# A change to a kernel

A Trainium2 kernel in Tile for eight cores. Each change is traced through the code before it is run; then its result is given, and at the end why.

## The inputs

From the reference program:

~~~python
kernel_name = 'mk_macaron_d1_jaxref_r4_f051a0'
~~~

The reference program's inputs, by name, type and shape, before any split over the cores:

~~~text
L0_attn_x: bfloat16 [1, 2048, 512]
L0_attn_wq: bfloat16 [512, 512]
L0_attn_wk: bfloat16 [512, 128]
L0_attn_wv: bfloat16 [512, 128]
L0_attn_wo: bfloat16 [512, 512]
L0_ffn_router_w: bfloat16 [8, 512]
L0_ffn_w1: bfloat16 [8, 512, 256]
L0_ffn_w2: bfloat16 [8, 512, 256]
L0_ffn_w3: bfloat16 [8, 256, 512]
~~~

## The kernel

This version passes the check below.

~~~python
import math
import ml_dtypes
import numpy as np
from concourse import bass, mybir
F = mybir.dt.float32
B = mybir.dt.bfloat16
AF = mybir.ActivationFunctionType
AL = mybir.AluOpType
ENG = mybir.EngineType
T, D, QH, KVH, HD, G = 2048, 512, 16, 4, 32, 4
NE, DFF = 8, 256
NC_ = 8
TOK = T // NC_
P = 128
GROUPS = [list(range(8))]
EPS = 1e-5
SAFE = 60.0
def input_shard_spec():
    return {}
def _tables():
    freqs = 1.0 / 10000.0 ** (np.arange(0, HD, 2, dtype=np.float32) / HD)
    t = np.arange(T, dtype=np.float32)
    ang = t[:, None] * freqs[None, :]
    cos = np.tile(np.cos(ang), (1, 2))
    sin = np.tile(np.sin(ang), (1, 2))
    cs = np.zeros((NC_, P, 2 * TOK + 17), np.float32)
    for c in range(NC_):
        tok = 8 * np.arange(TOK) + c
        cs[c, :, :TOK] = np.tile(cos[tok].T, (4, 1))
        cs[c, :, TOK:2 * TOK] = np.tile(sin[tok].T, (4, 1))
        p = np.arange(P)
        tk = 8 * (p % 16) + p // 16
        tq = 8 * np.arange(16) + c
        cs[c, :, 2 * TOK:-1] = (tk[:, None] <= tq[None, :])
        cs[c, :, -1] = c
    rot = np.zeros((P, 2 * P + 4), np.float32)
    rot[:, :P] = np.eye(P)
    for g in range(4):
        for d in range(16):
            rot[g * 32 + d + 16, P + g * 32 + d] = -1.0
            rot[g * 32 + d, P + g * 32 + d + 16] = 1.0
        rot[g * 32:g * 32 + 32, 2 * P + g] = 1.0
    bf = ml_dtypes.bfloat16
    return cs.astype(bf), rot.astype(bf)
def kernel(tc, ins, outs):
    nc = tc.nc
    out = outs[0]
    x = ins["L0_attn_x"]
    cs_np, rot_np = _tables()
    cs_d = nc.inline_tensor(cs_np, name="rope_mask_tables")
    rot_d = nc.inline_tensor(rot_np, name="rot_ident")
    pid = nc.sync.partition_id()
    from contextlib import ExitStack
    with ExitStack() as es:
        cst = es.enter_context(tc.sbuf_pool(name="cst", bufs=1))
        wk_ = es.enter_context(tc.sbuf_pool(name="wrk", bufs=2))
        gd = es.enter_context(tc.sbuf_pool(name="gd", bufs=1))
        ps = es.enter_context(tc.psum_pool(name="ps", bufs=1))
        xr = x[0].rearrange("(j r) d -> r j d", r=NC_)
        xin = [cst.tile([P, D], B, name=f"xin{t}") for t in range(2)]
        w1 = [cst.tile([P, 4, DFF], B, name=f"w1_{e}") for e in range(NE)]
        w2 = [cst.tile([P, 4, DFF], B, name=f"w2_{e}") for e in range(NE)]
        w3 = [cst.tile([P, 2, D], B, name=f"w3_{e}") for e in range(NE)]
        src = [(w1, "L0_ffn_w1"), (w2, "L0_ffn_w2"), (w3, "L0_ffn_w3")]
        def load_w(eng, i, e):
            tl, nm = src[i]
            eng.dma_start(out=tl[e][:], in_=ins[nm][e].rearrange("(k p) f -> p k f", p=P))
        ri = cst.tile([P, 2 * P + 4], B, name="ri")
        rw = cst.tile([NE, D], B, name="rw")
        load_w(nc.scalar, 0, 0)
        nc.scalar.dma_start(out=ri[:], in_=rot_d[:, :])
        nc.scalar.dma_start(out=rw[:], in_=ins["L0_ffn_router_w"][:, :])
        for t in range(2):
            nc.sync.dma_start(out=xin[t][:], in_=xr[bass.ds(pid, 1), t * P:(t + 1) * P, :].rearrange("o p d -> (o p) d"))
        load_w(nc.sync, 1, 0)
        load_w(nc.sync, 2, 0)
        for e in range(1, NE):
            for i in range(3):
                load_w(nc.sync, i, e)
        wk = cst.tile([P, 4, P], B, name="wk")
        nc.sync.dma_start(out=wk[:], in_=ins["L0_attn_wk"].rearrange("(p k) f -> p k f", p=P))
        wv = cst.tile([P, 4, P], B, name="wv")
        nc.sync.dma_start(out=wv[:], in_=ins["L0_attn_wv"].rearrange("(p k) f -> p k f", p=P))
        cs = cst.tile([P, 2 * TOK + 17], B, name="cs")
        nc.sync.dma_start(out=cs[:], in_=cs_d[bass.ds(pid, 1), :, :].rearrange("o p d -> (o p) d"))
        wq = cst.tile([P, 4, D], B, name="wq")
        nc.sync.dma_start(out=wq[:], in_=ins["L0_attn_wq"].rearrange("(p k) f -> p k f", p=P))
        wo = cst.tile([P, 4, D], B, name="wo")
        nc.sync.dma_start(out=wo[:], in_=ins["L0_attn_wo"].rearrange("(k p) f -> p k f", p=P))
        es.enter_context(tc.manual_schedule(engines={ENG.PE, ENG.Activation, ENG.DVE, ENG.Pool}))
        ident = ri[:, 0:P]
        rotm = ri[:, P:2 * P]
        gsum = ri[:, 2 * P:]
        mtile = lambda name, shape=(P, 512), dt=F: ps.tile(list(shape), dt, name=name, tag="m", bufs=2)
        nhalf = cst.tile([P, 1], F, name="nhalf")
        nc.gpsimd.memset(nhalf[:], -0.5)
        t8 = []
        for t in range(2):
            q_ = cst.tile([P, 8], F, name=f"t8_{t}")
            nc.vector.memset(q_[:], 3.0e38)
            t8.append(q_)
        warm = cst.tile([P, D], B, name="warm")
        nc.vector.memset(warm[:], 0.0)
        def keep_warm(n):
            wps = mtile("wps")
            for i in range(n):
                nc.tensor.matmul(wps[:], warm[:, 0:P], warm, start=True, stop=True)
        keep_warm(11)
        KTa = cst.tile([P, 2, 8, NC_, 16], B, name="KT")
        KT = [KTa[:, t] for t in range(2)]
        VW = KVH * (HD + 1) + KVH
        VAa = cst.tile([P, 2, 8, VW], B, name="VA")
        VA = [VAa[:, t] for t in range(2)]
        ev = [cst.tile([P, 2, NC_, 256], B, name=f"ev{t}") for t in range(2)]
        cc = es.enter_context(tc.collective(
            replica_groups=GROUPS, shared_outs=[a[:] for a in [KTa, VAa] + ev], sems=6))
        scopy, vcopy, pcopy = nc.scalar.copy, nc.vector.tensor_copy, nc.gpsimd.tensor_copy
        class Norm:
            def __init__(self, src):
                self.src = src
                self.mv = wk_.tile([P, 2], F, name="mv", tag="mv")
                self.ve = wk_.tile([P, 1], F, name="ve", tag="ve")
            def bn(self):
                self.st = wk_.tile([P, 6], F, name="st", tag="st")
                nc.vector.bn_stats(self.st[:], self.src)
                return self
            def aggr(self):
                nc.vector.bn_aggr(self.mv[:], self.st[:])
                nc.vector.tensor_scalar_add(self.ve[:], self.mv[:, 1:2], EPS)
                return self
            def stats(self):
                return self.bn().aggr()
            def rstd(self):
                self.rs = wk_.tile([P, 1], F, name="rs", tag="rs")
                nc.gpsimd.tensor_tensor(self.rs[:], self.ve[:], nhalf[:], op=AL.pow)
                return self
            def scale(self):
                self.xn = wk_.tile([P, D], B, name="xn", tag="xn")
                nc.vector.tensor_scalar(self.xn[:], self.src, self.mv[:, 0:1], self.rs[:], op0=AL.subtract, op1=AL.mult)
                return self
        def transpose_to(dst, xn, eng, eng2=None, strided=False):
            tp = mtile("tp", (P, 4, P), B)
            for k in range(4):
                nc.tensor.transpose(tp[:, k, :], xn[:, k::4] if strided else xn[:, k * P:(k + 1) * P], ident)
            if eng2:
                eng(dst[:, 0:2], tp[:, 0:2])
                eng2(dst[:, 2:4], tp[:, 2:4])
            else:
                eng(dst, tp[:])
        def router_logits(t, xnT):
            lg = mtile("lg", (P, NE))
            for k in range(4):
                nc.tensor.matmul(lg[:], xnT[:, k, :], rwT[:, k, :], start=(k == 0), stop=(k == 3))
            l = wk_.tile([P, NE], F, name="l", tag="l")
            nc.vector.tensor_copy(l[:], lg[:])
            return l
        def router_weights(t, l):
            m8 = wk_.tile([P, 8], F, name="m8", tag="m8")
            nc.vector.max(m8[:], l[:])
            mid = wk_.tile([P, 1], F, name="mid", tag="mid")
            nc.vector.tensor_scalar(mid[:], m8[:, 0:1], m8[:, 1:2], -0.5, op0=AL.add, op1=AL.mult)
            th = wk_.tile([P, NE], F, name="th", tag="th")
            nc.scalar.activation(th[:], l[:], AF.Tanh, bias=mid[:], scale=1.0)
            nc.vector.tensor_copy(t8[t][:, 0:2], m8[:, 0:2])
            r = wk_.tile([P, NE], F, name="r", tag="r")
            nc.vector.match_replace(r[:], t8[t][:], l[:], -3.0e38)
            sel = wk_.tile([P, NE], F, name="sel", tag="sel")
            nc.vector.tensor_tensor(sel[:], r[:], l[:], op=AL.not_equal)
            c0 = wk_.tile([P, NE], F, name="c0", tag="c0")
            nc.vector.scalar_tensor_tensor(c0[:], th[:], 1.0, sel[:], op0=AL.add, op1=AL.mult)
            c = wk_.tile([P, NE], B, name="c", tag="c")
            nc.vector.tensor_scalar(c[:], c0[:], 0.25, None, op0=AL.mult)
            return c
        def router_bcast(c, cb, eng, eng2=None):
            for h in range(2):
                cp = mtile("cp", (P, 4, P))
                for e in range(4):
                    nc.tensor.matmul(cp[:, e, :], c[:, 4 * h + e:4 * h + e + 1].to_broadcast([P, P]), ident, start=True, stop=True)
                (eng2 if h and eng2 else eng)(cb[:, 4 * h:4 * h + 4, :], cp[:])
        done = {}
        class Expert:
            def __init__(self, e, xnT, cb, tag):
                n = self.n = P
                self.e, self.xnT, self.cb = e, xnT, cb
                if len(tag) == 2:
                    self.gv = [ps.tile([P, 2, n], F, name="gv", tag=k, bufs=2)[:] for k in tag]
                else:
                    gv = ps.tile([P, 2, 2, n], F, name="gv", tag=tag, bufs=2)
                    self.gv = [gv[:, i] for i in range(2)]
            def mms(self, i, w):
                for f in range(2):
                    for k in range(4):
                        nc.tensor.matmul(self.gv[i][:, f, :], w[:, k, f * P:(f + 1) * P], self.xnT[:, k, :], start=(k == 0), stop=(k == 3))
            def mm(self, i):
                self.mms(i, (w1, w2)[i][self.e])
                return self
            def project(self):
                return self.mm(0).mm(1).silu()
            def silu(self):
                return self.tanh().gate()
            def tanh(self):
                self.th = wk_.tile([P, 2, self.n], F, name="fth", tag="fth", bufs=3)
                nc.scalar.activation(self.th[:], self.gv[0], AF.Tanh, scale=0.5)
                return self
            def gate(self):
                self.u = wk_.tile([P, 2, self.n], B, name="fu", tag="fu", bufs=4)
                nc.vector.scalar_tensor_tensor(self.u[:], self.th[:], 1.0, self.gv[0], op0=AL.add, op1=AL.mult)
                return self
            def combine(self):
                n = self.n
                uc = wk_.tile([P, 2, n], B, name="fuc", tag="fuc", bufs=3)
                nc.vector.tensor_mul(uc[:], self.u[:], self.cb.unsqueeze(1).to_broadcast([P, 2, n]))
                self.h = wk_.tile([P, 2, n], B, name="fh", tag="fh", bufs=12)
                nc.vector.scalar_tensor_tensor(self.h[:], uc[:], 0.5, self.gv[1], op0=AL.mult, op1=AL.mult)
                return self
            def all(self):
                return self.project().combine()
            def down(self, accs):
                e, i = self.e, done.setdefault(id(accs), [0, accs])
                n = D // len(accs)
                for q, a in enumerate(accs):
                    self.down_part(a, slice(q * n, q * n + n), i[0])
                i[0] += 1
            def down_part(self, a, c, i):
                for f in range(2):
                    nc.tensor.matmul(a, self.h[:, f, :], w3[self.e][:, f, c], start=(i == 0 and f == 0), stop=(i == NE - 1 and f == 1))
        def ptile(name, tag, bufs=2):
            return ps.tile([P, D], F, name=name, tag=tag, bufs=bufs)
        xnTj = [cst.tile([P, 4, P], B, name=f"xnTj{t}") for t in range(2)]
        cbj = [cst.tile([P, NE, P], B, name=f"cbj{t}") for t in range(2)]
        def ffn1(e, t, tag="s"):
            return Expert(e, xnTj[t][:], cbj[t][:, e, :], tag)
        n0, n1 = [Norm(xin[t][:]) for t in range(2)]
        n0.stats().rstd()
        n1.bn()
        n0.scale()
        n1.aggr().rstd()
        rwT = cst.tile([P, 4, NE], B, name="rwT")
        rps = mtile("rps", (P, 4, NE), B)
        for k in range(4):
            nc.tensor.transpose(rps[:, k, :], rw[:, k * P:(k + 1) * P], ri[0:NE, 0:NE])
        nc.scalar.copy(rwT[:], rps[:])
        transpose_to(xnTj[0][:], n0.xn, vcopy)
        n1.scale()
        l0 = router_logits(0, xnTj[0][:])
        c0 = router_weights(0, l0)
        queue = [ffn1(0, 0).mm(0)]
        transpose_to(xnTj[1][:], n1.xn, scopy)
        queue[0].mm(1).silu()
        queue.append(ffn1(1, 0).project())
        router_bcast(c0, cbj[0][:], vcopy, scopy)
        queue.append(ffn1(2, 0, "o").mm(0).mm(1))
        pd = []
        for kb in range(8):
            t_ = cst.tile([P, 4, 4, P], B, name=f"pd{kb}")
            if kb:
                nc.gpsimd.memset(t_[:, :, :, 0:16 * kb], 0.0)
            pd.append(t_)
        vb = [cst.tile([P, VW], B, name=f"vb{t}") for t in range(2)]
        vbh = [vb[t][:, 0:KVH * (HD + 1)].rearrange("p (g d) -> p g d", g=4) for t in range(2)]
        for t in range(2):
            nc.gpsimd.memset(vb[t][:], 1.0)
        one4 = cst.tile([4, P], B, name="one4")
        nc.gpsimd.memset(one4[:], 1.0)
        qza = cst.tile([P, 2, 4, 4, P], B, name="qz")
        qz = [qza[:, t] for t in range(2)]
        for t in range(2):
            nc.gpsimd.memset(qz[t], 0.0)
        x1 = [cst.tile([P, D], F, name=f"x1_{t}") for t in range(2)]
        xnT2 = [cst.tile([P, 4, P], B, name=f"xnT2_{t}") for t in range(2)]
        for ex in queue[:2]:
            ex.combine()
        queue[2].silu().combine()
        queue.append(ffn1(3, 0, "m").all())
        c1 = router_weights(1, router_logits(1, xnTj[1][:]))
        b0 = ffn1(0, 1, "o").project()
        acc1 = [[ptile(f"acc1{t}", "o")[:]] for t in range(2)]
        queue.append(ffn1(4, 0).all())
        queue.pop(0).down(acc1[0])
        queue.append(ffn1(5, 0).all())
        queue.pop(0).down(acc1[0])
        router_bcast(c1, cbj[1][:], scopy)
        queue.pop(0).down(acc1[0])
        bq = [b0.combine()]
        queue.pop(0).down(acc1[0])
        for e in range(6, NE):
            queue.append(ffn1(e, 0).all())
            queue.pop(0).down(acc1[0])
        bq.append(ffn1(1, 1).all())
        def ffn1_b(e, tag="s"):
            bq.append(ffn1(e, 1, tag).all())
            bq.pop(0).down(acc1[1])
        while queue:
            queue.pop(0).down(acc1[0])
        nc.vector.tensor_add(x1[0][:], acc1[0][0], xin[0][:])
        nA = Norm(x1[0][:]).stats().rstd().scale()
        wkr = cst.tile([P, 4, KVH, 2, HD // 2], B, name="wkr")
        wkv = wk[:].rearrange("p k (g i d) -> p k g i d", g=4, i=2)
        for k in range(4):
            nc.gpsimd.tensor_scalar_mul(wkr[:, k, :, 0, :], wkv[:, k, :, 1, :], -1.0)
            nc.gpsimd.tensor_copy(wkr[:, k, :, 1, :], wkv[:, k, :, 0, :])
        ffn1_b(2)
        ffn1_b(3, "m")
        wqp = cst.tile([P, 4, 4, KVH, HD], B, name="wqp")
        for k in range(4):
            (scopy if k < 2 else nc.gpsimd.tensor_copy)(wqp[:, k, :, :, :], wq[:, k, :].rearrange("p (g h d) -> p h g d", g=4, h=4))
        kT = [cst.tile([P, P], B, name=f"kT{t}") for t in range(2)]
        qT = [cst.tile([P, 4, P], B, name=f"qT{t}") for t in range(2)]
        def cos_sin(t):
            return cs[:, t * P:(t + 1) * P], cs[:, TOK + t * P:TOK + (t + 1) * P]
        def kv(t):
            X = xnT2[t]
            cosb, sinb = cos_sin(t)
            pk = ps.tile([P, 3, P], F, name="pk", tag="m", bufs=2)
            for i in range(3):
                for k in range(4):
                    if i == 2:
                        nc.tensor.matmul(pk[:, 2, :], X[:, k, :], wv[:, k, :], start=(k == 0), stop=(k == 3))
                    else:
                        w = wk[:, k, :] if i == 0 else wkr[:, k].rearrange("p g i d -> p (g i d)")
                        nc.tensor.matmul(pk[:, i, :], w, X[:, k, :], start=(k == 0), stop=(k == 3))
            ka = wk_.tile([P, P], F, name="ka", tag="ka")
            kb_ = wk_.tile([P, P], F, name="kb", tag="kb")
            nc.scalar.copy(vbh[t][:, :, 0:HD], pk[:, 2, :].rearrange("p (g d) -> p g d", g=4))
            nc.vector.tensor_mul(ka[:], pk[:, 0, :], cosb)
            nc.vector.tensor_mul(kb_[:], pk[:, 1, :], sinb)
            nc.vector.tensor_add(kT[t][:], ka[:], kb_[:])
            box["n"] = cc.remote_dma_broadcast_einops(KT[t], kT[t][:], remote_sem=cc.sems[t], repeat="R p (k j) -> S p k R j", sizes={"k": 8})
            nc.vector.tensor_mul(k2[t][:], kT[t][:], kT[t][:])
        k2 = [cst.tile([P, P], B, name=f"k2_{t}") for t in range(2)]
        box = {}
        def v_send(t, eng):
            nps = mtile("nps", (P, 4))
            nc.tensor.matmul(nps[:], k2[t][:], gsum, start=True, stop=True)
            eng(vb[t][:, KVH * (HD + 1):], nps[:])
            n = box["n"] + cc.remote_dma_broadcast_einops(VA[t], vb[t][:], remote_sem=cc.sems[t], repeat="R (k j) f -> S (R j) k f", sizes={"k": 8})
            cc.wait_inc(cc.sems[t], n, acquire=[KT[t], VA[t]])
        def q_proj_part(t, pq, hs):
            for h in hs:
                for k in range(4):
                    nc.tensor.matmul(pq[:, h, :], wqp[:, k, h].rearrange("p g d -> p (g d)"), xnT2[t][:, k, :], start=(k == 0), stop=(k == 3))
        def q_copy(pq, eng):
            qb = wk_.tile([P, 4, P], B, name="qb", tag="qb", bufs=1)
            eng(qb[:], pq[:])
            return qb
        def q_proj(t, eng):
            pq = ps.tile([P, 4, P], F, name="pq", tag="m", bufs=2)
            q_proj_part(t, pq, range(4))
            return q_copy(pq, eng)
        def q_cos(t, qb, eng):
            a = wk_.tile([P, 4, P], B, name="ra", tag="ra", bufs=1)
            eng.tensor_mul(a[:], qb[:], cos_sin(t)[0].unsqueeze(1).to_broadcast([P, 4, P]))
            return a
        def q_rope(t, qb, a):
            sinb = cos_sin(t)[1]
            pr = ps.tile([P, 4, P], F, name="pr", tag="m", bufs=2)
            nc.tensor.matmul(pr[:], rotm, qb[:], start=True, stop=True)
            b_ = wk_.tile([P, 4, P], B, name="rb", tag="rb", bufs=1)
            nc.vector.tensor_mul(b_[:], pr[:], sinb.unsqueeze(1).to_broadcast([P, 4, P]))
            nc.vector.tensor_add(qT[t][:], a[:], b_[:])
        def q_spread(t, engs):
            for g in range(4):
                rows = slice(32 * g, 32 * g + 32)
                engs[g](qz[t][rows, g], qT[t][rows])
        qm = cst.tile([4, 2], F, name="qm")
        dg4 = cst.tile([4, 2, 4], B, name="dg4")
        qg = cst.tile([P, 2, KVH], F, name="qg")
        sb = cst.tile([P, 24], F, name="sb")
        fx = cst.tile([P, 24], F, name="fx")
        mx = cst.tile([P, 2], B, name="mx")
        safe = cst.tile([1, 2], mybir.dt.int32, name="safe")
        q2 = xnTj
        def q_squares(t, qb, eng):
            eng.tensor_mul(q2[t][:], qb[:], qb[:])
        def q_max(t):
            nq = mtile("nq", (4, D))
            nc.tensor.matmul(nq[:], gsum, q2[t][:], start=True, stop=True)
            nc.vector.tensor_reduce(qm[:, t:t + 1], nq[:], axis=mybir.AxisListType.X, op=AL.max)
            nc.vector.tensor_scalar(dg4[:, t], ident[0:4, 0:4], qm[:, t:t + 1], None, op0=AL.mult)
        def q_bcast(t):
            qp = mtile("qp", (P, 4))
            nc.tensor.matmul(qp[:], one4[:], dg4[:, t], start=True, stop=True)
            nc.vector.tensor_copy(qg[:, t], qp[:])
        def key_bounds(c, k, t):
            pr = wk_.tile([P, 8, KVH], F, name="kpr", tag="kpr")
            nc.vector.tensor_mul(pr[:], VA[k][:, :, KVH * (HD + 1):], qg[:, t].unsqueeze(1).to_broadcast([P, 8, KVH]))
            nc.vector.tensor_reduce(sb[:, c], pr[:], axis=mybir.AxisListType.X, op=AL.max)
            nc.vector.tensor_scalar(fx[:, c], sb[:, c], SAFE * SAFE * HD, 1.0 / math.sqrt(HD), op0=AL.is_le, op1=AL.mult)
        def bound_max(t):
            nc.vector.tensor_reduce(mx[:, t:t + 1], sb[:, 8 * t:8 + 16 * t], axis=mybir.AxisListType.X, op=AL.max)
        def bound(t):
            mp = mtile("mp", (1, P), B)
            nc.tensor.transpose(mp[:], mx[:, t:t + 1], ident)
            m2 = wk_.tile([1, 1], F, name="m2", tag="m2")
            nc.vector.tensor_reduce(m2[:], mp[:], axis=mybir.AxisListType.X, op=AL.max)
            nc.vector.tensor_scalar(safe[:, t:t + 1], m2[:], SAFE * SAFE * HD, None, op0=AL.is_le)
        def guard(t):
            ok = nc.values_load(safe[0:1, t:t + 1], min_val=0, max_val=1)
            with tc.If(ok < 1):
                guarded(t)
        def guarded(t):
            f1 = lambda name, n=1: gd.tile([P, n], F, name=name)
            ws = wk_.tile([P, 1024], F, name="gw", tag="pt", bufs=4)
            io, ss, thr = ws[:, 0:512], ws[:, 512:1024], f1("thr", 4)
            m, m1, rd, oa = f1("gm"), f1("gm1"), f1("grd"), f1("goa", HD + 1)
            neg, pp, pT = [pd[i][:].rearrange("p g h n -> p (g h n)")[:, 0:512] for i in (1, 2, 3)]
            nc.gpsimd.iota(io, pattern=[[128, 4], [1, 8], [8, 16]], base=0, channel_multiplier=-8, allow_small_or_imprecise_dtypes=True)
            nc.gpsimd.iota(thr[:], pattern=[[-512, 4]], base=8 * P * t, channel_multiplier=0, allow_small_or_imprecise_dtypes=True)
            cf = f1("cf")
            nc.gpsimd.tensor_copy(cf[:], cs[:, 2 * TOK + 16:2 * TOK + 17])
            nc.vector.tensor_scalar(thr[:], thr[:], cf[:], None, op0=AL.add)
            ktf = KTa[:].rearrange("p t k r j -> p (t k r j)")
            vaf = VAa[:].rearrange("p t k f -> p (t k f)")
            qzf = qz[t].rearrange("p g h n -> p (g h n)")
            with tc.For_i(0, QH) as i:
                def scores(ch):
                    sp = mtile("gs")
                    nc.tensor.matmul(sp[:], qzf[:, bass.ds(i * P, P)], ktf[:, bass.ds(ch * 512, 512)], start=True, stop=True)
                    nc.vector.tensor_scalar(neg, io, thr[:, bass.ds(ch, 1)], -1e30, op0=AL.is_gt, op1=AL.mult)
                    nc.vector.scalar_tensor_tensor(ss, sp[:], 1.0 / math.sqrt(HD), neg, op0=AL.mult, op1=AL.add)
                nc.vector.memset(m[:], -3e38)
                nc.vector.memset(oa[:], 0.0)
                with tc.For_i(0, 2 + 2 * t) as ch:
                    scores(ch)
                    nc.vector.tensor_reduce(m1[:], ss, axis=mybir.AxisListType.X, op=AL.max)
                    nc.vector.tensor_tensor(m[:], m[:], m1[:], op=AL.max)
                nc.vector.tensor_scalar_mul(m[:], m[:], -1.0)
                with tc.For_i(0, 2 + 2 * t) as ch:
                    scores(ch)
                    nc.scalar.activation(pp, ss, AF.Exp, bias=m[:], scale=1.0)
                    tp = mtile("gt", (P, 4, P), B)
                    for k in range(4):
                        nc.tensor.transpose(tp[:, k, :], pp[:, k * P:k * P + P], ident)
                    nc.vector.tensor_copy(pT.rearrange("p (k n) -> p k n", k=4), tp[:])
                    op = mtile("go", (P, HD + 1))
                    for k in range(4):
                        nc.tensor.matmul(op[:], pT[:, k * P:k * P + P], vaf[:, bass.ds(ch * (4 * VW) + k * VW + (i // G) * (HD + 1), HD + 1)], start=(k == 0), stop=(k == 3))
                    nc.vector.tensor_add(oa[:], oa[:], op[:])
                nc.vector.reciprocal(rd[:], oa[:, HD:HD + 1])
                nc.vector.tensor_scalar(osb[t][:, bass.ds(i * HD, HD)], oa[:, 0:HD], rd[:], None, op0=AL.mult)
            if t == 0:
                for p_ in pd[1:4]:
                    nc.vector.memset(p_[:], 0.0)
        b4 = ffn1(4, 1).mm(0)
        transpose_to(xnT2[0][:], nA.xn, scopy, strided=True)
        b4.mm(1).tanh()
        bq.pop(0).down(acc1[1])
        kv(0)
        qb = q_proj(0, scopy)
        v_send(0, vcopy)
        qa = q_cos(0, qb, nc.gpsimd)
        nc.scalar.activation(q2[0][:], qb[:], AF.Square)
        bq.append(b4.gate().combine())
        b5 = ffn1(5, 1).mm(0).mm(1).tanh()
        q_rope(0, qb, qa)
        q_max(0)
        q_spread(0, [vcopy, scopy, pcopy, pcopy])
        bq.pop(0).down(acc1[1])
        b6 = ffn1(6, 1, "o").mm(0).mm(1).tanh()
        q_bcast(0)
        key_bounds(slice(0, 8), 0, 0)
        bound_max(0)
        bq.pop(0).down(acc1[1])
        bq.append(b5.gate().combine())
        bq.append(b6.gate().combine())
        mask = cs[:, 2 * TOK:2 * TOK + 16]
        osb = [cst.tile([P, D], B, name=f"osb{t}") for t in range(2)]
        x2 = [cst.tile([P, D], F, name=f"x2_{t}") for t in range(2)]
        xnT3 = [cst.tile([P, 4, P], B, name=f"xnT3_{t}") for t in range(2)]
        cb2 = [cst.tile([P, NE, P], B, name=f"cb2_{t}") for t in range(2)]
        class Attention:
            def __init__(self, t, order, extra):
                self.t, self.extra = t, extra
                self.pieces = [(kb, gs) for kb in order for gs in ([range(4)] if kb - 8 * t >= 4 else [range(2), range(2, 4)])]
                self.first, self.last = order[0], order[-1]
                self.left = len(self.pieces)
                self.pts = {}
                self.o = None
            def scores(self, kb, gs):
                t = self.t
                diag = kb >= 8 * t
                if kb not in self.pts:
                    self.pts[kb] = pd[kb - 8 * t] if diag else wk_.tile([P, 4, 4, P], B, name="pt", tag="pt", bufs=4)
                pt = self.pts[kb]
                lo = max(0, 16 * (kb - 8 * t))
                n = P - lo
                kt = KT[kb // 8][:, kb % 8, :, :].rearrange("p r j -> p (r j)")
                sp = ps.tile([P, len(gs), 1024 // len(gs)], F, name="sc", tag="s", bufs=2)
                s = sp[:, :, 0:4 * n].rearrange("p g (h j) -> p g h j", h=4)
                for i, g in enumerate(gs):
                    if diag:
                        nc.tensor.matmul(s[:, i], kt, qz[t][:, g, :, lo:P], start=True, stop=True)
                    else:
                        rows = slice(32 * g, 32 * g + 32)
                        nc.tensor.matmul(s[:, i], kt[rows], qT[t][rows, :, lo:P], start=True, stop=True, tile_position=(32 * g, 0))
                g0, g1 = gs[0], gs[-1] + 1
                nc.scalar.activation(pt[:, g0:g1, :, lo:P], s, AF.Exp, scale=fx[:, 8 * t + kb:8 * t + kb + 1])
                if diag:
                    dg = pt[:, g0:g1, :, lo:lo + 16].rearrange("p g h j -> p (g h) j")
                    nc.gpsimd.tensor_mul(dg, dg, mask.unsqueeze(1).to_broadcast([P, 4 * len(gs), 16]))
            def pv(self, kb, gs):
                if self.o is None:
                    self.ob = [ps.tile([P, D], F, name=f"o{i}", tag="o", bufs=2) for i in range(2)]
                    self.o = [a[:, 0:8 * (HD + 1)].rearrange("p (h d) -> p h d", h=8) for a in self.ob]
                pt = self.pts[kb]
                for g in gs:
                    gp = g // 2
                    start = kb == self.first and g % 2 == 0
                    for h in range(4):
                        nc.tensor.matmul(self.o[gp][:, 4 * (g % 2) + h, :], pt[:, g, h, :], VA[kb // 8][:, kb % 8, g * (HD + 1):(g + 1) * (HD + 1)],
                                         start=(start and h == 0), stop=(kb == self.last), skip_group_check=True)
                self.left -= 1
                if self.left == 0:
                    for i in range(2):
                        rd = wk_.tile([P, 8, 1], F, name="rd", tag="rd")
                        nc.vector.reciprocal(rd[:], self.o[i][:, :, HD:HD + 1])
                        nc.vector.tensor_mul(osb[self.t][:, 256 * i:256 * i + 256].rearrange("p (h d) -> p h d", h=8), self.o[i][:, :, 0:HD], rd[:].to_broadcast([P, 8, HD]))
            def warm(self, gp, n):
                for _ in range(n):
                    nc.tensor.matmul(self.ob[gp][:, 8 * (HD + 1):D], warm[:, 0:P], warm[:, 8 * (HD + 1):D],
                                     start=False, stop=False, skip_group_check=True)
        def attention(parts):
            wait = []
            for at in parts:
                for n, (kb, gs) in enumerate(at.pieces):
                    at.scores(kb, gs)
                    wait.append((at, kb, gs))
                    last = None
                    while len(wait) > 3 or (at is not wait[0][0] and len(wait) > 1):
                        last = wait.pop(0)
                        last[0].pv(*last[1:])
                    k = at.extra(n)
                    if k and last and last[0].left:
                        last[0].warm(last[2][-1] // 2, k)
            for at, kb, gs in wait:
                at.pv(kb, gs)
        def out_proj(t, eng, eng2=None):
            oT = wk_.tile([P, 4, P], B, name="oT", tag="oT")
            transpose_to(oT[:], osb[t], eng, eng2)
            return oT
        def out_proj2(t, oT, ks):
            if 0 in ks:
                box["po"] = mtile("po")
            for k in ks:
                nc.tensor.matmul(box["po"][:], oT[:, k, :], wo[:, k, :], start=(k == 0), stop=(k == 3))
        def out_proj3(t):
            nc.vector.tensor_add(x2[t][:], box["po"][:], x1[t][:])
            return Norm(x2[t][:])
        def extra_a(n):
            if n == 0:
                box["b7"] = ffn1(7, 1, "m").mm(0).mm(1).tanh()
                bq.pop(0).down(acc1[1])
            elif n == 1:
                bq.append(box["b7"].gate().combine())
                bq.pop(0).down(acc1[1])
            elif n == 2:
                bq.pop(0).down(acc1[1])
                nc.vector.tensor_add(x1[1][:], acc1[1][0], xin[1][:])
                box["n"] = Norm(x1[1][:]).stats().rstd()
            elif n == 3:
                box["n"].scale()
            elif n == 5:
                bound(0)
            elif n == 6:
                transpose_to(xnT2[1][:], box["n"].xn, vcopy, strided=True)
            elif n == 7:
                kv(1)
                box["pq"] = ps.tile([P, 4, P], F, name="pq", tag="m", bufs=2)
                q_proj_part(1, box["pq"], (0, 1))
            elif n == 8:
                q_proj_part(1, box["pq"], (2, 3))
                box["qb"] = q_copy(box["pq"], scopy)
                nc.scalar.activation(q2[1][:], box["qb"][:], AF.Square)
                box["qa"] = q_cos(1, box["qb"], nc.vector)
            elif n == 9:
                v_send(1, vcopy)
                q_rope(1, box["qb"], box["qa"])
            elif n == 10:
                q_max(1)
            elif n == 11:
                q_bcast(1)
                key_bounds(slice(8, 16), 0, 1)
                q_spread(1, [vcopy] * 4)
            return 0
        x1h = [cst.tile([P, D], B, name=f"x1h{q}") for q in range(2)]
        ha = []
        def ffn2_a(e, tag="m"):
            return Expert(e, xnT3[0][:], cb2[0][:, e, :], tag)
        def extra_b(n):
            if n == 0:
                guard(0)
            elif n == 1:
                key_bounds(slice(16, 24), 1, 1)
                bound_max(1)
            elif n == 2:
                box["oT"] = out_proj(0, vcopy)
            elif n == 3:
                out_proj2(0, box["oT"], range(4))
                box["n"] = out_proj3(0).stats().rstd()
            elif n == 4:
                bound(1)
                box["n"].scale()
                return 1
            elif n == 7:
                transpose_to(xnT3[0][:], box["n"].xn, vcopy)
            elif n == 8:
                box["l"] = router_logits(0, xnT3[0][:])
                box["c"] = router_weights(0, box["l"])
            elif n == 11:
                router_bcast(box["c"], cb2[0][:], vcopy)
            if 12 <= n < 28:
                if n % 2 == 0:
                    ha.append(ffn2_a(n // 2 - 6).mm(0))
                else:
                    ha[-1].mm(1).silu().combine()
            if n == 16:
                nc.vector.tensor_copy(x1h[0][:], x1[1][:])
                nc.vector.tensor_sub(x1h[1][:], x1[1][:], x1h[0][:])
            return 0
        at_b = Attention(1, [0, 8, 15, 9, 14, 10, 13, 11, 12] + list(range(1, 8)), extra_b)
        attention([Attention(0, [7, 0, 1, 2, 3, 4, 5, 6], extra_a), at_b])
        yb = [cst.tile([P, D], B, name=f"yb{t}") for t in range(2)]
        ov = out[0].rearrange("(t p r) d -> t p r d", t=2, r=NC_)
        def finish(t, acc, h, sem):
            c = slice(256 * h, 256 * h + 256)
            nc.vector.tensor_add(yb[t][:, c], acc, x2[t][:, c])
            n = cc.remote_dma_broadcast_einops(ev[t][:, h], yb[t][:, c], remote_sem=cc.sems[sem], repeat="R p f -> S p R f")
            cc.wait_inc(cc.sems[sem], n, acquire=[ev[t][:, h]])
            nc.sync.dma_start(out=ov[t][:, :, c], in_=ev[t][:, h])
        guard(1)
        accA = [ptile("accA", "s")[:]]
        po = ptile("po", "s")
        for q in range(2):
            nc.tensor.matmul(po[:], ident, x1h[q][:], start=(q == 0), stop=False)
        for e in range(2):
            ha[e].down(accA)
        oT = wk_.tile([P, 4, P], B, name="oT", tag="oT")
        transpose_to(oT[:], osb[1], vcopy)
        ha[2].down(accA)
        for k in range(4):
            nc.tensor.matmul(po[:], oT[:, k, :], wo[:, k, :], start=False, stop=(k == 3))
        nB = Norm(po[:]).stats().rstd().scale()
        nc.scalar.copy(x2[1][:], po[:])
        for e in range(3, NE):
            ha[e].down(accA)
        transpose_to(xnT3[1][:], nB.xn, vcopy)
        def ffn2_b(e):
            return Expert(e, xnT3[1][:], cb2[1][:, e, :], {2: "s", 3: "m", 6: "s", 7: "om"}.get(e, "o"))
        cB = router_weights(1, router_logits(1, xnT3[1][:]))
        hb = []
        for h in range(2):
            hb.append(ffn2_b(h).project())
            finish(0, accA[0][:, 256 * h:256 * h + 256], h, 2 + h)
        accB = [ps.tile([P, 256], F, name="accB0", tag="s", bufs=2)[:]]
        router_bcast(cB, cb2[1][:], scopy)
        hb.append(ffn2_b(2).mm(0).mm(1).tanh())
        for h in range(2):
            hb[h].combine()
        hb[2].gate().combine()
        hb.append(ffn2_b(3).all())
        accB.append(ps.tile([P, 256], F, name="accB1", tag="m", bufs=2)[:])
        hb[0].down(accB)
        for e in range(4, NE - 1):
            hb.append(ffn2_b(e).all())
            hb[e - 3].down(accB)
        ex = ffn2_b(NE - 1).mm(0).silu().mm(1).combine()
        for e in range(NE - 4, NE - 1):
            hb[e].down(accB)
        for h in range(2):
            ex.down_part(accB[h], slice(256 * h, 256 * h + 256), NE - 1)
            finish(1, accB[h], h, 4 + h)
~~~

## The check

Each version is built for the chip and then run in the instruction-level simulator with its race detector on. The run must end, and the outputs must be finite and agree with the reference within bounds. A version can fail by a data race, a semaphore race, a deadlock, NaN or inf, wrong values, a read of memory that it has not written, or a refusal by the build. The simulator fills memory that was never written with NaN and refuses most reads of bytes that still belong to an earlier tile. Tile gives a tile its slot at its first write; tiles of one tag take their slots in the order in which the code first writes them, while other ready work may be reordered; a deadlock over slots is found when the kernel is built.

## Change 1, to the kernel above

~~~diff
--- before.py
+++ after.py
@@ -310,7 +310,6 @@
             return cs[:, t * P:(t + 1) * P], cs[:, TOK + t * P:TOK + (t + 1) * P]
         def kv(t):
             X = xnT2[t]
-            cosb, sinb = cos_sin(t)
             pk = ps.tile([P, 3, P], F, name="pk", tag="m", bufs=2)
             for i in range(3):
                 for k in range(4):
@@ -319,6 +318,9 @@
                     else:
                         w = wk[:, k, :] if i == 0 else wkr[:, k].rearrange("p g i d -> p (g i d)")
                         nc.tensor.matmul(pk[:, i, :], w, X[:, k, :], start=(k == 0), stop=(k == 3))
+            return pk
+        def kv_send(t, pk):
+            cosb, sinb = cos_sin(t)
             ka = wk_.tile([P, P], F, name="ka", tag="ka")
             kb_ = wk_.tile([P, P], F, name="kb", tag="kb")
             nc.scalar.copy(vbh[t][:, :, 0:HD], pk[:, 2, :].rearrange("p (g d) -> p g d", g=4))
@@ -445,7 +447,7 @@
         transpose_to(xnT2[0][:], nA.xn, scopy, strided=True)
         b4.mm(1).tanh()
         bq.pop(0).down(acc1[1])
-        kv(0)
+        kv_send(0, kv(0))
         qb = q_proj(0, scopy)
         v_send(0, vcopy)
         qa = q_cos(0, qb, nc.gpsimd)
@@ -526,7 +528,7 @@
                     at.scores(kb, gs)
                     wait.append((at, kb, gs))
                     last = None
-                    while len(wait) > 3 or (at is not wait[0][0] and len(wait) > 1):
+                    while len(wait) > (4 if at is parts[0] and n == 3 else 3) or (at is not wait[0][0] and len(wait) > 1):
                         last = wait.pop(0)
                         last[0].pv(*last[1:])
                     k = at.extra(n)
@@ -547,38 +549,35 @@
             nc.vector.tensor_add(x2[t][:], box["po"][:], x1[t][:])
             return Norm(x2[t][:])
         def extra_a(n):
-            if n == 0:
+            if n == 1:
                 box["b7"] = ffn1(7, 1, "m").mm(0).mm(1).tanh()
-                bq.pop(0).down(acc1[1])
-            elif n == 1:
+            elif n == 2:
                 bq.append(box["b7"].gate().combine())
                 bq.pop(0).down(acc1[1])
-            elif n == 2:
+                bq.pop(0).down(acc1[1])
+            elif n == 3:
                 bq.pop(0).down(acc1[1])
                 nc.vector.tensor_add(x1[1][:], acc1[1][0], xin[1][:])
                 box["n"] = Norm(x1[1][:]).stats().rstd()
-            elif n == 3:
+            elif n == 4:
                 box["n"].scale()
-            elif n == 5:
-                bound(0)
             elif n == 6:
                 transpose_to(xnT2[1][:], box["n"].xn, vcopy, strided=True)
             elif n == 7:
-                kv(1)
-                box["pq"] = ps.tile([P, 4, P], F, name="pq", tag="m", bufs=2)
-                q_proj_part(1, box["pq"], (0, 1))
-            elif n == 8:
-                q_proj_part(1, box["pq"], (2, 3))
-                box["qb"] = q_copy(box["pq"], scopy)
+                box["qb"] = q_proj(1, vcopy)
                 nc.scalar.activation(q2[1][:], box["qb"][:], AF.Square)
                 box["qa"] = q_cos(1, box["qb"], nc.vector)
+            elif n == 8:
+                box["pk"] = kv(1)
+                q_rope(1, box["qb"], box["qa"])
+                kv_send(1, box["pk"])
             elif n == 9:
+                q_max(1)
+            elif n == 10:
                 v_send(1, vcopy)
-                q_rope(1, box["qb"], box["qa"])
-            elif n == 10:
-                q_max(1)
+                q_bcast(1)
+                bound(0)
             elif n == 11:
-                q_bcast(1)
                 key_bounds(slice(8, 16), 0, 1)
                 q_spread(1, [vcopy] * 4)
             return 0
~~~

### Trace

1. Hunks in order.
 - `kv` loses `cosb, sinb` and ends with `return pk`. The new `kv_send(t, pk)` holds the rest: `ka`, `kb`, `vbh[t]`, `kT[t]`, the broadcast on `cc.sems[t]`, `box["n"]`, `k2[t]`.
 - The first call becomes `kv_send(0, kv(0))`.
 - The `attention` threshold is 4 instead of 3 for `parts[0]` at `n == 3`. This touches the first `pv`, hence tag "o".
 - `extra_a` moves expert 7 to n = 1 and 2, the downs to n = 2 and 3, the norm to n = 3 and 4, `q_proj` to n = 7 (copied by `vcopy`), kv and rope to n = 8, `q_max` to n = 9, and `v_send`, `q_bcast`, `bound(0)` to n = 10. This touches tags "m", "o" and "qb", and `box`, `bq`, `safe`.

2. Names in the split. `kv` still uses `X`, `pk`, `wk`, `wkr`, `wv`. `kv_send` uses `cosb, sinb`, now taken from `cos_sin(t)` inside it, plus `k2` and `box`, both assigned before the first call. For t = 0 the instruction order is the old one, since the arguments are evaluated first. Closed.

3. PSUM layout. Tag "s" has two slots of 4 KiB (`[P, len(gs), 1024 // len(gs)]` fp32), which is four banks. "m" and "o" have two banks each. The total is eight and stays so.

4. Queue `bq`. Before attention: `[b0]`, then expert 1, then `ffn1_b(2)` pops 0 and `ffn1_b(3)` pops 1, leaving [2, 3]. The pop after `b4.mm(1)` takes 2, b4 is appended, the pop after `q_spread` takes 3, and the one after `bound_max(0)` takes 4. Then 5 and 6 are appended. In the new `extra_a`, n = 2 appends 7 and pops 5 and 6, and n = 3 pops 7. The counter in `done` therefore runs 0 to 7 over the experts, so `start` falls on expert 0 and `stop` on expert 7. At n = 3 the list is not empty before its pop. The count is right.

5. Do the attention accumulators claim "o" before `acc1[1]` is released? Write order in "o" is: expert 2, b0, `acc1[0]`, `acc1[1]`, b6, then `o0`, `o1`. b6's slot frees at its `combine`, before attention. `acc1[1]` frees at `nc.vector.tensor_add(x1[1][:], acc1[1][0], xin[1][:])`, now in `extra_a(3)`. The PE order is manual, so a `pv` placed before the downs of n = 3 would wait for a slot that those very downs must free.
 Pieces of part 0: kb 7 gives one, kb 0 to 3 two each, kb 4 to 6 one each, 12 in all.
 - n = 0, 1, 2: `len(wait)` is 1, 2, 3, so no pv.
 - n = 3: 4 entries, and `4 > 4` is false, so no pv. `extra_a(3)` issues the last down and the add.
 - n = 4: 5 entries against 3, so two pops: (7, all) and (0, 0..1).
 The first `pv` follows the down on PE. It waits for the DVE add, which waits only for that down. With a threshold of 3 at n = 3 the cycle would exist; the new expression closes it.

6. Does one more pending piece need another probability slot? For t = 0, `diag = kb >= 8 * t` is always true, so `pts` takes `pd[kb]`, eight separate tiles. Tag "pt" is not used. At the start of part 1, `wait` holds three old pieces plus one; the second clause pops until only the new entry is left, so the last `pv` of part 0 precedes `extra_b(0)`. Closed.

7. Tag "m", slot by slot. The last tile before attention is `qp` from `q_bcast(0)`, read by a vector copy.
 - n = 1: b7's `gv`, held to its `combine` at n = 2. No other "m" tile is written meanwhile.
 - n = 6: `tp`, freed by `vcopy`. n = 7: `pq`, freed by `vcopy` into `qb`.
 - n = 8: `pk` and then `pr` are live together, which is two slots. `pk` needs one from `tp` or earlier. `pr` needs the one from `pq`, whose copy stands earlier on DVE.
 On DVE the n = 8 order is the `pr` multiply, the add to `qT[1]`, then the `pk` multiplies. PE's order is `pk` matmuls, then rotation. Neither waits for something behind it. `pk` is also read by the ACT copy into `vbh[1]`, which waits only for `pk`.
 - n = 9: `nq` takes a slot freed by the n = 8 readers. n = 10: `nps`, `qp`, `mp` come in turn, each freed by a DVE read issued before the next DVE reader.
 No cycle appears.

8. PSUM contents and banks. `pk` and `pr` are different tiles and so different banks, and DVE reading `pr` while ACT reads `pk` is no collision. The PSUM page of the Trainium skill says a `first_mm` clears bits over the bank but not data; the three groups in `pk` run one after another, and each finishes before the next starts. DVE and ACT both read `pk`: the multiplies and `nc.scalar.copy` share a bank, which that page calls a collision if simultaneous. Tile serializes any same-bank pair of two engines within a tensor, and both reads stay under that tracking.

9. `box["n"]` has two uses. Norm is stored at n = 3, scaled at n = 4, and read at n = 6 (`box["n"].xn`). `kv_send(1, …)` overwrites it with the increment count at n = 8, and `v_send(1)` adds to it at n = 10. Nothing stores between 8 and 10; `extra_b(3)` is later. For t = 0, `v_send(0)` used its value before attention.

10. Semaphore 1. The K broadcast goes at n = 8 and the V broadcast and `wait_inc(cc.sems[1], n, acquire=[KT[1], VA[1]])` at n = 10, one wait for the sum as before. The first reader of `KT[1]` is kb = 8, piece 2 of part 1; of `VA[1]`, `key_bounds(slice(16, 24), 1, 1)` at part 1's n = 1. Both follow n = 10. `vb[1]` gets values from ACT at n = 8 and norms at n = 10, before its send; `k2[1]` is written at n = 8 and read at n = 10.

11. Moved reads on the query side. `q2[1]` is `xnTj[1]`, overwritten by Square at n = 7; its last reader is b7 at n = 1, earlier on PE. `qb` and `ra` have one slot each, and their t = 0 readers ended in `q_rope(0)`. `qT[1]` is written at n = 8, spread at n = 11, and read from part 1's piece 0. `dg4[:, 1]` is written at n = 9 and read by `q_bcast(1)` at n = 10; `qg[:, 1]` then feeds `key_bounds(slice(8, 16), 0, 1)` at n = 11, whose `fx` columns 8 to 15 are first used by part 1.

12. `bound(0)` at n = 10 reads `mx[:, 0:1]`, written before attention, and writes `safe[:, 0:1]`, read by `guard(0)` in `extra_b(0)`. The order holds. `vcopy` of `pq` reads fp32 PSUM and writes bf16 SBUF, which is legal for VectorE.

13. Weighing. No fault was found. The riskiest access is the first write of `o0` and `o1` against `acc1[1]`, closed by the `4 if at is parts[0] and n == 3 else 3` line. Next is the pair `pk`, `pr` filling tag "m", closed by `q_copy` ahead of it. The arithmetic is unchanged. The unseen issue of the collective's waits leaves a small remainder. The forecast is that it passes.

Verdict before the run: it passes the check (chance of passing: 91 in 100).

### Result

The version passed the check.

## Why change 1 passed

A near version deadlocked:

~~~text
concourse.bass_interp.DeadlockException: Deadlock detected!
Tile o1_920 (needed by I-929, InstMatmult from kernel.py::512) is waiting for a slot of tag 'o' of pool 'ps' (bufs=2); all of that tag's slots are held by acc11_452, o0_919.
If the tiles on a line above must be live at the same time, raise bufs= for their tag or give some of them another tag.
Core 0, ins I-930, InstMatmult from kernel.py::512 deadlocked waiting for instruction I-929, InstMatmult from kernel.py::512 to start in instruction I-930
Core 0, ins I-931, InstMatmult from kernel.py::512 deadlocked waiting for instruction I-930, InstMatmult from kernel.py::512 to start in instruction I-931
[cut]
~~~

From that version to this one:

~~~diff
--- before.py
+++ after.py
@@ -529,5 +529,5 @@
                     wait.append((at, kb, gs))
                     last = None
-                    while len(wait) > 3 or (at is not wait[0][0] and len(wait) > 1):
+                    while len(wait) > (4 if at is parts[0] and n == 3 else 3) or (at is not wait[0][0] and len(wait) > 1):
                         last = wait.pop(0)
                         last[0].pv(*last[1:])
~~~

The change moves expert 7 one piece later, so the last `bq.pop(0).down(acc1[1])` and the `tensor_add` into `x1[1]` now sit in `extra_a(3)`. The weak place is tag "o" with `bufs=2`: the first `pv` writes `o0` and `o1`, and `acc1[1]` keeps one of the two slots until that add has read it.

Pieces of part 0 come one per trip, and `extra_a(n)` runs after the pops. At n = 3 `wait` holds four entries. With the plain `len(wait) > 3` the first `pv`, covering `range(4)`, is issued before `extra_a(3)`. `o0` takes the slot that b6's `gv` left, and `o1` needs the slot of `acc1[1]`. The remaining down stands behind that matmul on the manually scheduled TensorE queue, so the slot can never be freed.

The near version's message shows this: `o1_920` waits for tag 'o', "held by acc11_452, o0_919". The only line that differs is the threshold `(4 if at is parts[0] and n == 3 else 3)`. It makes `4 > 4` false, so the first `pv` comes at n = 4, after the down and the add. That rule comes from the code and the message.

On a chip. No chip run of this version is shown, and a pass in the simulator leaves that open.

The trace in hindsight. The forecast was right, and step 5 decided it: no `pv` at n = 3, two pops at n = 4, and the cycle with a threshold of 3, which the near version's run shows. Step 10's "first reader of `KT[1]` is kb = 8, piece 2 of part 1" stands: in part 1 kb 0 gives pieces 0 and 1, counted from 0, so the first piece of kb 8 is piece 2, and its `scores` run at n = 2. Step 10's "first reader … of `VA[1]`, `key_bounds(slice(16, 24), 1, 1)` at part 1's n = 1" also stands. The pass settles the doubt left about the unseen waits, in the simulator only.

To carry over. When work that frees an accumulator's PSUM slot moves to a later trip of a software pipeline on a manually ordered engine, count by hand at which trip the first write of the tile of that tag that needs this slot is issued, and check that the last use of the old tile is issued before it.
